# A change to a kernel

A Trainium2 kernel in raw Bass. Each change is traced through the code before it is run; then its result is given, and at the end why.

## The inputs

From the reference program:

~~~python
kernel_name = 'mk_conv_seq_d2_conv_nchw96_d1e003'
~~~

The reference program's inputs, by name, type and shape:

~~~text
x: float32 [16, 96, 64, 64]
L0_conv_fc1_w: float32 [96, 96]
L0_conv_fc1_b: float32 [96]
L0_conv_fc1_s: float32 [96]
L0_conv_fc1_t: float32 [96]
L0_conv_ew: float32 [192, 192]
L0_conv_eb: float32 [192]
L0_conv_es: float32 [192]
L0_conv_et: float32 [192]
L0_conv_fc2_w: float32 [96, 192]
L0_conv_fc2_b: float32 [96]
L0_conv_fc2_s: float32 [96]
L0_conv_fc2_t: float32 [96]
L1_conv_w1: float32 [576, 96]
L1_conv_g1: float32 [576]
L1_conv_b1: float32 [576]
L1_conv_m1: float32 [576]
L1_conv_v1: float32 [576]
L1_conv_wd: float32 [576, 1, 3, 3]
L1_conv_gd: float32 [576]
L1_conv_bd: float32 [576]
L1_conv_md: float32 [576]
L1_conv_vd: float32 [576]
L1_conv_w2: float32 [96, 576]
L1_conv_g2: float32 [96]
L1_conv_b2: float32 [96]
L1_conv_m2: float32 [96]
L1_conv_v2: float32 [96]
~~~

## The kernel

This version passes the check below. Parts that the changes do not touch are left out, as marked.

~~~python
import concourse.bass as bass
from concourse import mybir
from contextlib import ExitStack
B, C, H, W = 16, 96, 64, 64
WS = 8
NODES = WS * WS
O = 2 * C
KN = 8
HID = 576
FULL, HALF = HID // 128, HID % 128
PAIRS = (H // WS) * (W // WS) // 2
CHUNKS = H // WS
PPC = PAIRS // CHUNKS
CW = WS * W
STRIP = 16
STRIPS = H // STRIP
SLOTS = PAIRS // STRIPS
TAPS = 9
PADW = W + 2
ONE128 = 128
NPAIRS, NSTRIPS = B * PAIRS, B * STRIPS
def valid(v, n):
    return not isinstance(v, int) or 0 <= v < n
FC1_AT = {1: 0, 2: 1, 4: 2, 5: 3}
SSQ_AT = {2: 0, 3: 1, 5: 2, 6: 3}
NORMS_AT = 7
DIAG_AT = {8: 0, 10: 1, 11: 2, 12: 3}
INV_AT = {9: 0, 11: 1, 12: 2, 13: 3}
XN_AT = {10: 0, 12: 1, 13: 2, 14: 3}
# ... lines 30 to 35 left out
TAP_COUNTS = [5, 4, 4, 6, 4, 5, 6, 6]
ORDER = ('ssq', 'fc1', 'inv', 'fc2', 'w1', 'w2')
STORE_AT = {o + 1: q for o, q in W2_AT.items() if q % 2 == 1}
FIRST = [(g, k) for k in range(1, TAPS) for g in (0, 1)]
SECOND = [(g, k) for k in range(1, TAPS) for g in (2, 3, 4)]
TAP_AT = {2 + n: (FIRST + SECOND)[sum(TAP_COUNTS[:n]):sum(TAP_COUNTS[:n + 1])]
          for n in range(SLOTS)}
def w1_slot(gr, m):
    return next(o for o, parts in W1_AT.items() if (gr, m) in parts)
def due_in(table, b, p):
    found = []
    for o in sorted(table, reverse=True):
        if (p - o) % SLOTS == 0:
            k = (p - o) // SLOTS - 2
            if valid(STRIPS * b + k, NSTRIPS):
                found.append((o, k % STRIPS, STRIPS * b + k, table[o]))
    return found
def misc_jobs(b, p):
    jobs = []
# ... lines 55 to 73 left out
    jobs.sort(key=lambda job: ORDER.index(job[0]))
    return jobs
PART_STARTS = (0.25, 0.5, 0.75)
def part_of(jobs, part):
    return [k for k in range(len(jobs)) if sum(k >= f * len(jobs) for f in PART_STARTS) == part]
def jobs_in(b, upto=PAIRS):
    return sum(len(misc_jobs(b, p)) for p in range(16 if b < 0 else 0, upto))
PER_IMAGE = jobs_in(1)
BEFORE = {-1: 0, 0: jobs_in(-1)}
# ... lines 83 to 86 left out
def jobs_before(b):
    return BEFORE[b] if isinstance(b, int) else BEFORE[1] + (b - 1) * PER_IMAGE
def job_at(b, p, kind, which):
    n = 0
    for pp in range(16 if isinstance(b, int) and b < 0 else 0, PAIRS):
        for j in misc_jobs(b, pp):
            n += 1
            if pp == p and j[0] == kind and j[-1] == which:
                return jobs_before(b) + n
    raise AssertionError((b, p, kind, which))
def bank_of(b, p, k):
    if not isinstance(b, int):
        b = 1
    return (jobs_before(b) + jobs_in(b, p) + k) % 2
def when(b, p, ago):
    p -= ago
    return (b, p) if p >= 0 else (b - 1, p + PAIRS)
def tap_number(s, g, k):
    k -= 1
    return s * 5 * (TAPS - 1) + (2 * k + g if g < 2 else 2 * (TAPS - 1) + 3 * k + g - 2) + 1
def due(count):
    return not isinstance(count, int) or count > 0
def build(nc, x, p97, p128, rows97, consts, consts128, consts16, out):
    f32, f16, u32 = mybir.dt.float32, mybir.dt.float16, mybir.dt.uint32
    ALU, ACT, AX = mybir.AluOpType, mybir.ActivationFunctionType, mybir.AxisListType
    ctx = ExitStack()
    with ctx:
        def sb(name, shape, dt=f32):
            return ctx.enter_context(nc.sbuf_tensor(name, shape, dt))
        def pb(name, shape):
            return ctx.enter_context(nc.psum_tensor(name, shape, f32))
        def sem(name):
            return ctx.enter_context(nc.semaphore(name))
        w97 = sb("w97", [C + 1, P97])
        w128 = sb("w128", [128, P128])
        cst = sb("cst", [128, CF])
        ones = sb("ones", [C, 1])
        onesq = sb("onesq", [128, 4 * PPC, C + 1])
        eye128 = sb("eye128", [128, 128])
        c16 = sb("c16", [128, C16], f16)
        wVU = sb("wVU", [C + 1, 2, O])
        l0sc = sb("l0sc", [C, 2])
# ... lines 129 to 132 left out
        tmp2 = sb("tmp2", [C, 2])
        zrow = sb("zrow", [128, W])
        expo = sb("expo", [128, 1])
        def col97(k):
            return w97[0:C, k:k + 1]
        fc1T = w97[0:C, 0:C]
        w1T = w97[0:C, C:C + HID]
        V97 = C + HID
        fc2T = w128[:, 0:3 * C].rearrange("p (k c) -> p k c", k=3)
        w2T = w128[:, 3 * C:8 * C].rearrange("p (g c) -> p g c", g=5)
        wd = w128[:, 8 * C:8 * C + 45].rearrange("p (g k) -> p g k", g=5)
        bnp = w128[:, 8 * C + 45:8 * C + 85].rearrange("p (n g) -> p n g", n=8)
        o_ = 8 * C + 85
        fc2s_row, g2_row, v2_row = (w128[:, o_ + k * C:o_ + (k + 1) * C] for k in range(3))
        nbias = cst[:, 0:1]
        maskw = cst[:, 1:17].rearrange("p (win k) -> p win k", win=2)
        eye = cst[:, 81:81 + NODES]
        I2 = c16[:, 0:NODES]
        Imask = c16[:, 64:128]
        negI = c16[:, 192:256]
        LK = c16[0:32, 256:256 + KN * 128].rearrange("p (k m) -> p k m", k=KN)
        xin = sb("xin", [C, 2, 4 * CW])
        xres = sb("xres", [C, 4, CW])
        y = sb("y", [C + 1, CHUNKS, CW])
        xn = sb("xn", [C + 1, 4, CW])
        xs = sb("xs", [C + 1, 4, CW])
        ysq = sb("ysq", [C, 2, CW])
        ssq = sb("ssq", [128, 4 * PPC])
        clamped = sb("clamped", [128, 4 * PPC])
        inv = sb("inv", [128, 4 * PPC])
        sqn = sb("sqn", [128, 4 * PPC])
        diag = sb("diag", [128, 2, PPC, 128])
        invb = sb("invb", [C + 1, 2, CW])
        top8 = sb("top8", [128, 2, 8])
        idx = sb("idx", [128, 2, 8], u32)
        feat = sb("feat", [128, 2, 2, 2 * KN], f16)
        featT = sb("featT", [32, 2, NODES], f16)
        VU = sb("VU", [128, 2, 2, O])
        MV = sb("MV", [128, 2, 2, (KN + 1) * NODES])
        g = sb("g", [128, 2, 3, NODES, KN + 1])
        gflat = g[:, 0].rearrange("p c n k -> p (c n k)")
        c16f = gflat[:, 0:C16]
        r97 = g[0:C + 1, 1].rearrange("p c n k -> p (c n k)")[:, 0:3 * O]
        hid = sb("hid", [128, 2, PPC, 3, NODES])
        x1 = sb("x1", [C, H, W])
        hpad = sb("hpad", [128, 5, STRIP + 2, PADW])
        acc = sb("acc", [128, 2, 5, STRIP * W])
        res = sb("res", [C, 2, CW])
        pmisc = [pb(f"pmisc{k}", [128, 512]) for k in range(2)]
        pscore = pb("pscore", [128, 512])
        pself = pb("pself", [128, 512])
        pone = pb("pone", [128, KN, NODES])
        pvu = pb("pvu", [128, 512])
        pg = [pb(f"pg{k}", [128, 512]) for k in range(2)]
# ... lines 187 to 196 left out
        score_ready, top8_ready, idx_ready, a_ready, feat_ready = (sem(n) for n in (
            "score_ready", "top8_ready", "idx_ready", "a_ready", "feat_ready"))
        featT_ready, featT_evac, onehot_in, onehot_ready = (sem(n) for n in (
            "featT_ready", "featT_evac", "onehot_in", "onehot_ready"))
# ... lines 201 to 206 left out
        def image_loop(eng, image, tail):
            image(-1, 16, PAIRS)
            image(0, 0, PAIRS)
            with eng.Fori(1, B - 1) as b:
                image(b, 0, PAIRS)
            image(B - 1, 0, PAIRS)
            image(B, 0, tail)
        @block.sync
        def _(sp):
            xv = x.rearrange("b c row col -> b c (row col)")
            ov = out.rearrange("b c row col -> b c (row col)")
            def load_half(b, h):
                sp.dma_start(xin[:, h, :], xv[b, :, h * 4 * CW:(h + 1) * 4 * CW]).then_inc(xin_load[h], 16)
            def load_res(b, c):
                sp.dma_start(xres[:, c % 4, :], xv[b, :, c * CW:(c + 1) * CW]).then_inc(xres_load[c % 4], 16)
            sp.dma_start(w97[:, :], p97).then_inc(w97_load, 16)
            load_half(0, 0)
            sp.dma_start(w128[:, :], p128).then_inc(param_load, 16)
            sp.dma_start(r97[:, :], rows97).then_inc(param_load, 16)
            sp.dma_start(cst[:, :], consts).then_inc(param_load, 16)
            sp.dma_start(eye128[:, :], consts128).then_inc(param_load, 16)
            sp.dma_start(c16f[:, :], consts16).then_inc(param_load, 16)
            load_half(0, 1)
            def image(b, p0, p1):
                for p in range(p0, p1):
                    if p in (1, 8) and valid(b, B) and valid(b + 1, B):
                        h = p // 8
                        if due(count := CHUNKS * b + 4 * h + 4):
                            sp.wait_ge(ysq_ready, count)
                        sp.sem_inc(sp_passed, 1)
                        load_half(b + 1, h)
                    if isinstance(b, int) and b == -1 and p >= 28:
                        load_res(0, p - 28)
                    if p % 4 == 2:
                        bc, c = (b, (p - 6) // 4) if p >= 6 else (b - 1, CHUNKS - 1)
                        bl, cl = (bc, c + 4) if c < 4 else (bc + 1, c - 4)
                        if valid(bc, B) and valid(bl, B):
                            fb, fp = when(b, p, 1)
                            sp.wait_ge(misc_evac, job_at(fb, fp, "fc2", c))
                            sp.sem_inc(sp_passed, 1)
                            load_res(bl, cl)
                    for o, t, s, q in due_in(STORE_AT, b, p):
                        fb, fp = when(b, p, 1)
                        sp.wait_ge(misc_evac, job_at(fb, fp, "w2", q))
                        sp.sem_inc(sp_passed, 1)
                        c = 2 * t + q // 2
                        bs = b if p - o >= 2 * SLOTS else b - 1
                        sp.dma_start(ov[bs, :, c * CW:(c + 1) * CW], res[:, q // 2, :]).then_inc(
                            store_done[q // 2], 16)
            image_loop(sp, image, TAIL)
            for k in range(2):
                sp.wait_ge(store_done[k], 16 * NSTRIPS)
        @block.gpsimd
        def _(pool):
            pool.wait_ge(consts_ready, 2)
            def inverse_norms(b, p, bi, h):
                n = 2 * bi + h
                fb, fp = when(b, p, 1)
                if due(count := job_at(fb, fp, "ssq", 4 * h + 3)):
                    pool.wait_ge(misc_evac, count)
                if due(count := 4 * n):
                    pool.wait_ge(diag_ready, count)
                pool.sem_inc(pool_passed, 1)
                nc.gpsimd.tensor_scalar(clamped[:, :], ssq[:, :], 1e-24, None, ALU.max).then_inc(pool_step, 1)
                pool.wait_ge(pool_step, 3 * n + 1)
                nc.gpsimd.tensor_tensor(inv[:, :], clamped[:, :], expo[:, 0:1].to_broadcast([128, 4 * PPC]),
                                        ALU.pow).then_inc(pool_step, 1)
                pool.wait_ge(pool_step, 3 * n + 2)
                nc.gpsimd.tensor_tensor(sqn[:, :], ssq[:, :], inv[:, :], ALU.mult).then_inc(pool_step, 1)
                pool.wait_ge(pool_step, 3 * n + 3)
                if due(count := 4 * n):
                    pool.wait_ge(xn_ready, count)
                pool.sem_inc(pool_passed, 1)
                nc.gpsimd.tensor_scalar(onesq[:, :, C], sqn[:, :], -0.5, None, ALU.mult).then_inc(inv_ready, 1)
            def stationary_copy(bi, c):
                pool.wait_ge(xn_ready, CHUNKS * bi + c + 1)
                if due(count := PPC * (CHUNKS * bi + c - 3)):
                    pool.wait_ge(score_ready, count)
                pool.sem_inc(pool_passed, 1)
                nc.gpsimd.tensor_copy(xs[0:C, c % 4, :], xn[0:C, c % 4, :]).then_inc(xs_ready, 1)
            def image(b, p0, p1):
                for p in range(p0, p1):
                    h = 1 if p < 16 else 0
                    bi = b if h else b + 1
                    if p % 16 == NORMS_AT and valid(bi, B):
                        inverse_norms(b, p, bi, h)
                    if p % 16 in XN_AT and valid(bi, B):
                        stationary_copy(bi, 4 * h + XN_AT[p % 16])
            image_loop(pool, image, TAIL)
        @block.tensor
        def _(pe):
            def shared_job(b, p, k, job):
                n = jobs_before(b) + jobs_in(b if isinstance(b, int) else 1, p) + k
                if due(count := n - 1):
                    pe.wait_ge(misc_evac, count)
                ps = pmisc[bank_of(b, p, k)]
                kind = job[0]
                if kind == "fc1":
                    bi, c = job[1:]
                    if c % 4 == 0:
                        if due(count := 16 * (bi + 1)):
                            pe.wait_ge(xin_load[c // 4], count)
                    last = nc.tensor.matmul(ps[0:C, :], fc1T, xin[:, c // 4, (c % 4) * CW:(c % 4 + 1) * CW],
                                            start=True, stop=True)
                elif kind == "ssq":
                    bi, c = job[1:]
                    if due(count := CHUNKS * bi + c + 1):
                        pe.wait_ge(ysq_ready, count)
                    for j in range(PPC):
                        last = nc.tensor.matmul(ps[:, j:j + 1], ysq[:, c % 2, j * 128:(j + 1) * 128], ones[:, :],
                                                start=True, stop=True)
                elif kind == "inv":
                    bi, c = job[1:]
                    if due(count := CHUNKS * bi + c + 1):
                        pe.wait_ge(diag_ready, count)
                    for j in range(PPC):
                        last = nc.tensor.matmul(ps[0:C + 1, j * 128:(j + 1) * 128], onesq[:, (c % 4) * PPC + j, :],
                                                diag[:, c % 2, j, :], start=True, stop=True)
                elif kind == "fc2":
                    bc, c = job[1:]
                    if due(count := PAIRS * bc + PPC * (c + 1)):
                        pe.wait_ge(hid_ready, count)
                    hc = hid[:, c % 2]
                    pw = ps[0:C, :].rearrange("p (q win n) -> p q win n", q=PPC, win=2)
# ... lines 331 to 333 left out
                    nc.tensor.matmul(ps[0:C, :].rearrange("p (q n) -> p q n", q=PPC), fc2T[:, 0, :],
                                     hc[:, :, 0:2, :].rearrange("p q win n -> p q (win n)"), start=False, stop=False)
                    pe.wait_ge(xres_load[c % 4], 16 * (2 * bc + c // 4 + 1))
                    last = nc.tensor.matmul(ps[0:C, :].rearrange("p (win row col) -> p win row col", win=WS, row=WS),
                                            eye128[0:C, 0:C],
                                            xres[:, c % 4, :].rearrange("p (row win col) -> p win row col", row=WS,
                                                                        win=WS), start=False, stop=True)
                elif kind == "w1":
                    t, s, (gr, m) = job[1:]
                    if gr == 0 and m == 0:
                        c = min(2 * t + 2, CHUNKS - 1)
                        fb, fp = when(b, p, w1_slot(0, 0) + (3 if c % 2 == 0 else 7))
                        pe.wait_ge(misc_evac, job_at(fb, fp, "fc2", c))
                    top = STRIP * t - 1
                    if gr < FULL:
                        r0, r1 = 6 * m, 6 * m + 6
                        lo, hi = max(top + r0, 0), min(top + r1, H)
                        o = (lo - top - r0) * W
                        last = nc.tensor.matmul(ps[:, o:o + (hi - lo) * W], w1T[:, gr * 128:(gr + 1) * 128],
                                                x1[:, lo:hi, :], start=True, stop=True)
                    else:
                        for u in range(2):
                            first = top + 8 * u + 5 * m
                            lo, hi = max(first, 0), min(first + 5, H)
                            o = (lo - first) * W
                            last = nc.tensor.matmul(ps[64 * u:64 * u + 64, o:o + (hi - lo) * W],
                                                    w1T[:, FULL * 128:HID], x1[:, lo:hi, :], start=True, stop=True)
                else:
                    t, s, q = job[1:]
                    par = t % 2
                    if q == 0:
                        if due(count := 5 * (s + 1)):
                            pe.wait_ge(relu_done, count)
                    for gr in range(FULL):
                        nc.tensor.matmul(ps[0:C, 0:4 * W], w2T[:, gr, :], acc[:, par, gr, q * 4 * W:(q + 1) * 4 * W],
                                         start=(gr == 0), stop=False)
                    u = 64 * (q // 2)
                    nc.tensor.matmul(ps[0:C, 0:4 * W], w2T[u:u + 64, FULL, :],
                                     acc[u:u + 64, par, FULL, (q % 2) * 4 * W:(q % 2 + 1) * 4 * W],
                                     start=False, stop=False)
                    row = STRIP * t + 4 * q
                    last = nc.tensor.matmul(ps[0:C, 0:4 * W], eye128[0:C, 0:C], x1[:, row:row + 4, :],
                                            start=False, stop=True)
                last.then_inc(misc_ready, 1)
            def pair(p):
                p %= PAIRS
                return p // PPC, (p % PPC) * 128
            def scores(b, P, p):
                c, o = pair(p)
                if o == 0:
                    if due(count := CHUNKS * b + p // PPC + 1):
                        pe.wait_ge(xs_ready, count)
                if due(count := P):
                    pe.wait_ge(idx_ready, count)
                S = pscore[:, 0:NODES]
                for w in range(2):
                    at = slice(o + 64 * w, o + 64 * w + 64)
                    nc.tensor.matmul(S[64 * w:64 * w + 64, :], xs[:, c % 4, at], xn[:, c % 4, at], start=True, stop=False)
                for w in range(2):
                    last = nc.tensor.matmul(S[64 * w:64 * w + 64, :], Imask, negI, start=False, stop=True)
                last.then_inc(score_ready, 1)
            def feature_transpose(P, p):
                if due(count := P + 1):
                    pe.wait_ge(feat_ready, count)
                if due(count := P - 2):
                    pe.wait_ge(self_gelu, count)
                if due(count := P):
                    pe.wait_ge(featT_evac, count)
                nc.tensor.matmul(pself[0:32, 256:320], feat[:, p % 2].rearrange("p f n -> p (f n)"), I2,
                                 start=True, stop=True).then_inc(featT_ready, 1)
            def expand(P, p):
                if due(count := P + 1):
                    pe.wait_ge(featT_evac, count)
                if due(count := P):
                    pe.wait_ge(onehot_ready, count)
                for k in range(KN):
                    last = nc.tensor.matmul(pone[:, k, :], LK[:, k, :], featT[:, p % 2, :], start=True, stop=True)
                last.then_inc(onehot_in, 1)
            def values(P, p):
                c, o = pair(p)
                if due(count := P):
                    pe.wait_ge(vu_evac, count)
                for w in range(2):
                    nodes = y[:, c, o + NODES * w:o + NODES * (w + 1)]
                    for k in range(2):
                        h = 64 * (w ^ k)
                        last = nc.tensor.matmul(pvu[h:h + 64, O * w:O * (w + 1)], nodes, wVU[:, k, :], start=True,
                                                stop=True)
                last.then_inc(vu_ready, 1)
            def gather(P, p, part):
                n = 3 * P + part
                if due(count := n - 1):
                    pe.wait_ge(gelu_done, count)
                ps = pg[(3 * p + part) % 2]
                r = p % 2
                cols = [MV[:, r, w, 0:KN * NODES] for w in range(2)]
                if part < 2:
                    last = nc.tensor.matmul(ps[:, :], VU[:, r, part, 0:ONE128], cols[part], start=True, stop=True)
                else:
                    for w in range(2):
                        last = nc.tensor.matmul(ps[64 * w:64 * w + 64, :], VU[:, r, w, ONE128:O], cols[w],
                                                start=True, stop=True)
                last.then_inc(gather_ready, 1)
            def gather_self(P, p):
                r = p % 2
                pe.wait_ge(featT_evac, P + 3 if not isinstance(P, int) else min(P + 3, NPAIRS))
                for w in range(2):
                    nc.tensor.matmul(pself[:, 64 * w:64 * w + 64], VU[:, r, w, 0:ONE128], MV[:, r, w, KN * NODES:],
                                     start=True, stop=True)
                for w in range(2):
                    last = nc.tensor.matmul(pself[64 * w:64 * w + 64, 128:192], VU[:, r, w, ONE128:O],
                                            MV[:, r, w, KN * NODES:], start=True, stop=True)
                last.then_inc(self_ready, 1)
            pe.wait_ge(consts_ready, 1)
            def image(b, p0, p1):
                for p in range(p0, p1):
                    P = PAIRS * b + p
                    if isinstance(b, int) and b == -1 and p == 16 + NORMS_AT:
                        pe.wait_ge(consts_ready, 2)
                    jobs = misc_jobs(b, p)
                    if valid(P + 3, NPAIRS):
                        scores(b, P + 3, p + 3)
                    if valid(P, NPAIRS):
                        if due(count := P + 1):
                            pe.wait_ge(onehot_ready, count)
                        if due(count := P + 1):
                            pe.wait_ge(vu_evac, count)
                        gather(P, p, 0)
                    for k in part_of(jobs, 0):
                        shared_job(b, p, k, jobs[k])
                    if valid(P + 1, NPAIRS):
                        expand(P + 1, p + 1)
                    if valid(P + 2, NPAIRS):
                        feature_transpose(P + 2, p + 2)
                    if valid(P, NPAIRS):
                        gather(P, p, 1)
                    for k in part_of(jobs, 1):
                        shared_job(b, p, k, jobs[k])
                    if valid(P + 1, NPAIRS):
                        values(P + 1, p + 1)
                    if valid(P, NPAIRS):
                        gather(P, p, 2)
                    for k in part_of(jobs, 2):
                        shared_job(b, p, k, jobs[k])
                    if valid(P, NPAIRS):
                        gather_self(P, p)
                    for k in part_of(jobs, 3):
                        shared_job(b, p, k, jobs[k])
            image_loop(pe, image, TAIL)
        @block.scalar
        def _(act):
            def shared_evac(b, p, k, job):
                n = jobs_before(b) + jobs_in(b if isinstance(b, int) else 1, p) + k
                ps = pmisc[bank_of(b, p, k)]
                kind = job[0]
                act.wait_ge(misc_ready, n + 1)
                if kind == "fc1":
# ... lines 491 to 493 left out
                    if due(count := CHUNKS * (bi - 1) + c + 1):
                        act.wait_ge(xn_ready, count)
                    src = ps[0:C, :].rearrange("p (row win col) -> p row win col", row=WS, win=WS)
                    dst = y[0:C, c, :].rearrange("p (win row col) -> p row win col", win=WS, row=WS)
                    nc.scalar.activation(dst, src, ACT.Identity, bias=l0sc[:, 0:1],
                                         scale=col97(V97 + 1)).then_inc(misc_evac, 1)
                    act.wait_ge(misc_evac, n + 1)
                    nc.scalar.activation(ysq[:, c % 2, :], y[0:C, c, :], ACT.Square).then_inc(ysq_ready, 1)
                elif kind == "ssq":
                    bi, c = job[1:]
# ... lines 504 to 506 left out
                    nc.scalar.activation(ssq[:, (c % 4) * PPC:(c % 4 + 1) * PPC], ps[:, 0:PPC],
                                         ACT.Copy).then_inc(misc_evac, 1)
                elif kind == "inv":
                    bi, c = job[1:]
                    if due(count := CHUNKS * bi + c - 1):
                        act.wait_ge(xn_ready, count)
                    nc.scalar.activation(invb[:, c % 2, :], ps[0:C + 1, :], ACT.Copy).then_inc(misc_evac, 1)
                elif kind == "fc2":
                    bc, c = job[1:]
# ... lines 516 to 518 left out
                elif kind == "w1":
# ... lines 520 to 536 left out
                    else:
# ... lines 538 to 542 left out
                        else:
# ... lines 544 to 546 left out
                            for u in range(2):
# ... lines 548 to 552 left out
                                last = nc.scalar.activation(
                                    hpad[h:h + 64, gr, r0:r1, 1:W + 1],
                                    ps[h:h + 64, o:o + (r1 - r0) * W].rearrange("p (row col) -> p row col", col=W),
                                    ACT.Relu, bias=sh[h:h + 64, :], scale=sc[h:h + 64, :])
                            last.then_inc(misc_evac, 1)
                else:
                    t, s, q = job[1:]
                    cc = q // 2
                    if q % 2 == 0:
                        if due(count := 16 * s):
                            act.wait_ge(store_done[cc], count)
                    nc.scalar.activation(res[:, cc, (q % 2) * 4 * W:(q % 2 + 1) * 4 * W], ps[0:C, 0:4 * W],
                                         ACT.Identity, bias=sc2[:, 1:2]).then_inc(misc_evac, 1)
            def featT_copy(P, p):
                act.wait_ge(featT_ready, P + 1)
                if due(count := P - 1):
                    act.wait_ge(onehot_in, count)
                nc.scalar.activation(featT[:, p % 2, :], pself[0:32, 256:320], ACT.Copy).then_inc(featT_evac, 1)
            def feature_square(P, p):
                act.wait_ge(a_ready, P + 1)
                nc.scalar.activation(feat[:, p % 2, 1, :], feat[:, p % 2, 0, :], ACT.Square).then_inc(feat_ready, 1)
            def onehot(P, p):
                act.wait_ge(onehot_in, P + 1)
                if due(count := P - 1):
                    act.wait_ge(self_ready, count)
                for w in range(2):
                    h = 64 * w
                    last = nc.scalar.activation(MV[h:h + 64, p % 2, w, 0:KN * NODES].rearrange("p (n k) -> p n k", k=KN),
                                                pone[h:h + 64, :, :].rearrange("p k n -> p n k"), ACT.Relu,
                                                bias=nbias[h:h + 64, :], scale=1.0)
                last.then_inc(onehot_ready, 1)
            def vu_copy(P, p):
                act.wait_ge(vu_ready, P + 1)
                r = p % 2
                nc.scalar.activation(VU[:, r, :, :], pvu[:, 0:2 * O].rearrange("p (win o) -> p win o", win=2),
                                     ACT.Copy).then_inc(vu_evac, 1)
            def gelu(P, p, part):
                act.wait_ge(gather_ready, 3 * P + part + 1)
                if part == 0:
                    if due(count := P - 1):
                        act.wait_ge(hid_ready, count)
                nc.scalar.activation(g[:, p % 2, part, :, 0:KN],
                                     pg[(3 * p + part) % 2][:, :].rearrange("p (n k) -> p n k", k=KN),
                                     ACT.Gelu).then_inc(gelu_done, 1)
            def gelu_self(P, p):
                act.wait_ge(self_ready, P + 1)
                nc.scalar.activation(g[:, p % 2, :, :, KN],
                                     pself[:, 0:192].rearrange("p (c n) -> p c n", c=3),
                                     ACT.Gelu).then_inc(self_gelu, 1)
            def tap0(b, p, o, t, gr):
                m = 2 if gr < FULL else 1
                fb, fp = when(b, p, o - w1_slot(gr, m))
                act.wait_ge(misc_evac, job_at(fb, fp, "w1", (gr, m)))
                rows = STRIP if gr < FULL else STRIP // 2
                nc.scalar.activation(acc[:, t % 2, gr, 0:rows * W].rearrange("p (row col) -> p row col", col=W),
                                     hpad[:, gr, 0:rows, 0:W], ACT.Copy, scale=wd[:, gr, 0:1]).then_inc(tap0_done, 1)
            def relu2(s, par, gr):
                if due(count := tap_number(s, gr, TAPS - 1)):
                    act.wait_ge(tap_done, count)
                n = STRIP * W if gr < FULL else STRIP * W // 2
                nc.scalar.activation(acc[:, par, gr, 0:n], acc[:, par, gr, 0:n], ACT.Relu,
                                     bias=shd[:, gr:gr + 1], scale=scd[:, gr:gr + 1]).then_inc(relu_done, 1)
            def diagonals(bi, c):
                act.wait_ge(inv_ready, 2 * bi + c // 4 + 1)
                for j in range(PPC):
                    k = (c % 4) * PPC + j
                    last = nc.scalar.activation(diag[:, c % 2, j, :], eye128[:, :], ACT.Copy, scale=inv[:, k:k + 1])
                last.then_inc(diag_ready, 1)
# ... lines 621 to 625 left out
            def image(b, p0, p1):
                for p in range(p0, p1):
                    P = PAIRS * b + p
                    if isinstance(b, int) and b == -1 and p == 16 + NORMS_AT:
                        act.wait_ge(consts_ready, 2)
                    jobs = misc_jobs(b, p)
                    h = 1 if p < 16 else 0
                    bi = b if h else b + 1
                    if valid(P, NPAIRS):
                        gelu(P, p, 0)
                    for k in part_of(jobs, 0):
                        shared_evac(b, p, k, jobs[k])
                    for o, t, s, groups in due_in(TAP0_AT, b, p):
                        for gr in groups:
                            tap0(b, p, o, t, gr)
                    if valid(P + 1, NPAIRS):
                        onehot(P + 1, p + 1)
                    if valid(P + 2, NPAIRS):
                        featT_copy(P + 2, p + 2)
                    if valid(P, NPAIRS):
                        gelu(P, p, 1)
                    for k in part_of(jobs, 1):
                        shared_evac(b, p, k, jobs[k])
                    if p % 16 in DIAG_AT and valid(bi, B):
                        diagonals(bi, 4 * h + DIAG_AT[p % 16])
                    if valid(P + 1, NPAIRS):
                        vu_copy(P + 1, p + 1)
                    if valid(P, NPAIRS):
                        gelu(P, p, 2)
                    if valid(P + 3, NPAIRS):
                        feature_square(P + 3, p + 3)
                    for k in part_of(jobs, 2):
                        shared_evac(b, p, k, jobs[k])
                    if valid(P, NPAIRS):
                        gelu_self(P, p)
                    for k in part_of(jobs, 3):
                        shared_evac(b, p, k, jobs[k])
                    for o, t, s, groups in due_in(TAP0_LATE, b, p):
                        for gr in groups:
                            tap0(b, p, o, t, gr)
                    for _, t, s, groups in due_in(RELU2_AT, b, p):
                        for gr in groups:
                            relu2(s, t % 2, gr)
            image_loop(act, image, TAIL)
        @block.vector
        def _(dve):
            steps = [0]
            def step(ins):
                steps[0] += 1
                ins.then_inc(dve_setup, 1)
                dve.wait_ge(dve_setup, steps[0])
            nc.vector.memset(ones[:, :], 1.0)
            nc.vector.memset(y[C:C + 1, :, :], 1.0)
            nc.vector.memset(xs[C:C + 1, :, :], 1.0)
            dve.wait_ge(w97_load, 16)
            for k, v in ((0, V97), (1, V97 + 3)):
                step(nc.vector.tensor_tensor(l0sc[:, k:k + 1], col97(v), col97(v + 1), ALU.mult))
                step(nc.vector.tensor_tensor(l0sc[:, k:k + 1], l0sc[:, k:k + 1], col97(v + 2), ALU.add))
            dve.sem_inc(consts_ready, 1)
            nc.vector.memset(hpad[:, :, :, 0:1], 0.0)
            nc.vector.memset(hpad[:, :, :, W + 1:PADW], 0.0)
            nc.vector.memset(zrow[:, :], 0.0)
            nc.vector.memset(expo[:, :], -0.5)
            nc.vector.memset(onesq[:, :, :], 1.0)
            dve.wait_ge(param_load, 80)
            EPS = 1e-5
            nc.vector.tensor_scalar(bn[:, 0, :], bnp[:, 3, :], EPS, None, ALU.add).then_inc(bn_sqrt_in, 1)
            nc.vector.tensor_scalar(bn[:, 1, :], bnp[:, 7, :], EPS, None, ALU.add).then_inc(bn_sqrt_in, 1)
            nc.vector.tensor_scalar(tmp2[:, 0:1], col97(V97 + 9), EPS, None, ALU.add).then_inc(bn_sqrt_in, 1)
            nc.vector.tensor_scalar(v2_row, v2_row, EPS, None, ALU.add).then_inc(bn_sqrt_in, 1)
            step(nc.vector.tensor_copy(c16[:, :], c16f[:, :]))
            for r in range(2):
                for w in range(2):
                    v, u = 64 * w, 64 * (1 - w)
                    nc.vector.tensor_copy(MV[v:v + 64, r, w, KN * NODES:], eye[v:v + 64, :])
                    nc.vector.tensor_copy(MV[u:u + 64, r, w, KN * NODES:], eye[u:u + 64, :])
                    step(nc.vector.tensor_copy(MV[u:u + 64, r, w, 0:KN * NODES].rearrange("p (n k) -> p n k", k=KN),
                                               eye[u:u + 64, :].unsqueeze(2).to_broadcast([64, NODES, KN])))
            es = r97[:, 0:O]
            step(nc.vector.tensor_tensor(wVU[:, 1, :], r97[:, O:2 * O], r97[:, 2 * O:3 * O], ALU.subtract))
            step(nc.vector.tensor_tensor(wVU[:, 1, :], wVU[:, 1, :], es, ALU.mult))
            step(nc.vector.tensor_tensor(wVU[:, 0, :], r97[:, 2 * O:3 * O], es, ALU.mult))
            step(nc.vector.tensor_tensor(wVU[C:C + 1, 1, :], wVU[C:C + 1, 1, :],
                                         w97[C:C + 1, 0:O], ALU.add))
            dve.wait_ge(bn_sqrt_out, 3)
            step(nc.vector.reciprocal(bn[:, 0:2, :], bn[:, 0:2, :]))
            step(nc.vector.reciprocal(tmp2[:, 0:1], tmp2[:, 0:1]))
            for k, (sc, sh) in enumerate(((sc1, sh1), (scd, shd))):
                step(nc.vector.tensor_tensor(sc[:, :], bnp[:, 4 * k, :], bn[:, k, :], ALU.mult))
                step(nc.vector.tensor_tensor(sh[:, :], bnp[:, 4 * k + 2, :], sc[:, :], ALU.mult))
                step(nc.vector.tensor_tensor(sh[:, :], bnp[:, 4 * k + 1, :], sh[:, :], ALU.subtract))
            step(nc.vector.reciprocal(v2_row, v2_row))
            step(nc.vector.tensor_tensor(g2_row, g2_row, v2_row, ALU.mult))
            step(nc.vector.tensor_tensor(fc2T, fc2T, fc2s_row.unsqueeze(1).to_broadcast([128, 3, C]), ALU.mult))
            step(nc.vector.tensor_tensor(w2T, w2T, g2_row.unsqueeze(1).to_broadcast([128, 5, C]), ALU.mult))
            step(nc.vector.tensor_tensor(sc2[:, 0:1], col97(V97 + 6), tmp2[:, 0:1], ALU.mult))
            step(nc.vector.tensor_tensor(sc2[:, 1:2], col97(V97 + 8), sc2[:, 0:1], ALU.mult))
            nc.vector.tensor_tensor(sc2[:, 1:2], col97(V97 + 7), sc2[:, 1:2], ALU.subtract).then_inc(consts_ready, 1)
            def largest(P, p):
                if due(count := P + 1):
                    dve.wait_ge(score_ready, count)
                dve.sem_inc(dve_passed, 1)
                nc.vector.max(top8[:, p % 2, :], pscore[:, 0:NODES]).then_inc(top8_ready, 1)
            def indices(P, p):
                r = p % 2
                if due(count := P + 1):
                    dve.wait_ge(top8_ready, count)
                dve.sem_inc(dve_passed, 1)
                nc.vector.max_index(idx[:, r, :], top8[:, r, :], pscore[:, 0:NODES]).then_inc(idx_ready, 1)
            def feature_a(P, p):
                r = p % 2
                if due(count := P + 1):
                    dve.wait_ge(idx_ready, count)
                if due(count := P - 1):
                    dve.wait_ge(featT_ready, count)
                nc.vector.scalar_tensor_tensor(out=feat[:, r, 0, :].rearrange("p (win k) -> p win k", win=2),
                                               in0=idx[:, r, :].unsqueeze(1).to_broadcast([128, 2, KN]),
                                               scalar=-32.0, in1=maskw, op0=ALU.add, op1=ALU.mult).then_inc(a_ready, 1)
            def normalise(b, p, bi, c):
                fb, fp = when(b, p, 1)
                if due(count := job_at(fb, fp, "inv", c)):
                    dve.wait_ge(misc_evac, count)
                if due(count := PPC * (CHUNKS * bi + c - 3)):
                    dve.wait_ge(score_ready, count)
                if due(count := CHUNKS * bi + c - 3):
                    dve.wait_ge(xs_ready, count)
                nc.vector.tensor_tensor(xn[:, c % 4, :], y[:, c, :], invb[:, c % 2, :], ALU.mult).then_inc(xn_ready, 1)
            def maxima(P, p):
                c, j, r = (p % PAIRS) // PPC, p % PPC, p % 2
                if due(count := P + 1):
                    dve.wait_ge(self_gelu, count)
                nc.vector.tensor_reduce(hid[:, c % 2, j, :, :], g[:, r], op=ALU.max, axis=AX.X).then_inc(hid_ready, 1)
            def tap(s, sp_, gr, k):
                dy, dx = k // 3, k % 3
                n = STRIP if gr < FULL else STRIP // 2
                src = hpad[:, gr, dy:dy + n, dx:dx + W]
                dst = acc[:, sp_, gr, 0:n * W].rearrange("p (row col) -> p row col", col=W)
                wk = wd[:, gr, k:k + 1]
                if k == 1:
                    dve.wait_ge(tap0_done, 5 * s + gr + 1)
                else:
                    dve.wait_ge(tap_done, tap_number(s, gr, k - 1))
                nc.vector.scalar_tensor_tensor(out=dst, in0=src, scalar=wk, in1=dst, op0=ALU.mult,
                                               op1=ALU.add).then_inc(tap_done, 1)
            def image(b, p0, p1):
                for p in range(p0, p1):
                    P = PAIRS * b + p
# ... lines 773 to 778 left out
                    if new:
                        largest(P + 3, p + 3)
                    if p % 16 in XN_AT and valid(bi, B):
                        normalise(b, p, bi, 4 * h + XN_AT[p % 16])
                    for a in taps[2:3]:
# ... lines 784 to 788 left out
                    if new:
                        feature_a(P + 3, p + 3)
                    if valid(P - 1, NPAIRS):
                        maxima(P - 1, p - 1)
                    for a in taps[4:]:
                        tap(*a)
            image_loop(dve, image, TAIL)
TAIL = SLOTS + max(STORE_AT) + 1
P97 = C + HID + 12
P128 = 11 * C + 45 + 40
CF = 81 + NODES
C16 = 256 + KN * 128
def kernel(**inputs):
    import numpy as np
    import concourse.bacc as bacc
    from concourse.bass_utils import run_bass_kernel_spmd as run
    f = {k: np.ascontiguousarray(v) for k, v in inputs.items()}
    def l0(n):
        return f["L0_conv_" + n]
    def l1(n):
        return f["L1_conv_" + n]
    def grouped(v):
        v = v.reshape(HID, -1)
        full = v[:FULL * 128].reshape(FULL, 128, -1).transpose(1, 0, 2)
        half = np.concatenate([v[FULL * 128:]] * 2, 0)[:, None, :]
        return np.concatenate([full, half], 1)
    p97 = np.zeros((C + 1, P97), np.float32)
    p97[:C, :C] = l0("fc1_w").T
    p97[:C, C:C + HID] = l1("w1").T
    p97[C, :O] = l0("et")
    names = [l0("fc1_b"), l0("fc1_s"), l0("fc1_t"), l0("fc2_b"), l0("fc2_s"), l0("fc2_t"),
             l1("g2"), l1("b2"), l1("m2"), l1("v2")]
    for k, v in enumerate(names):
        p97[:C, C + HID + k] = v
    fc2T = l0("fc2_w").T
    zeros = np.zeros((O - ONE128, C), np.float32)
    p128 = np.concatenate([
        fc2T[:ONE128], np.concatenate([fc2T[ONE128:], zeros], 0), np.concatenate([zeros, fc2T[ONE128:]], 0),
        grouped(l1("w2").T).reshape(128, -1), grouped(l1("wd")).reshape(128, -1),
    ] + [grouped(l1(n)).reshape(128, 5) for n in ("g1", "b1", "m1", "v1", "gd", "bd", "md", "vd")]
        + [np.broadcast_to(v, (128, C)) for v in (l0("fc2_s"), l1("g2"), l1("v2"))], 1)
    ewT = l0("ew").T
    rows97 = np.zeros((C + 1, 3 * O), np.float32)
    rows97[:, :O] = l0("es")
    rows97[:C, O:2 * O] = ewT[:C]
    rows97[C, O:2 * O] = l0("eb")
    rows97[:C, 2 * O:] = ewT[C:]
    j = np.arange(128) % NODES - 32
    eye = np.eye(NODES, dtype=np.float32)
    cst = np.zeros((128, CF), np.float32)
    cst[:, 0] = 1 - j * j
    cst[:64, 1:9] = 1
    cst[64:, 9:17] = 1
    cst[:, 17:81] = 1
    cst[:, 81:] = np.concatenate([eye, eye], 0)
    c16 = np.zeros((128, C16), np.float32)
    c16[:, 0:64] = np.concatenate([eye, eye], 0)
    c16[:64, 64:192] = np.concatenate([eye, eye], 1)
    c16[:64, 192:256] = -8 * eye
    lk = np.zeros((2, 2, KN, KN, 2, NODES), np.float32)
    for w in range(2):
# ... lines 850 to 856 left out
    args = [nc.dram_tensor(f"in_{n}_dram", a.shape, mybir.dt.from_np(a.dtype), kind="ExternalInput").ap()
            for n, a in arrays.items()]
    out = nc.dram_tensor("out_0_dram", f["x"].shape, mybir.dt.float32, kind="ExternalOutput").ap()
# ... lines 860 to 863 left out
~~~

## The check

Each version is built for the chip and then run in the instruction-level simulator with its race detector on. The run must end, and the outputs must be finite and agree with the reference within bounds. A version can fail by a data race, a semaphore race, a deadlock, NaN or inf, wrong values, a read of memory that it has not written, or a refusal by the build. The simulator fills memory that was never written with NaN and refuses most reads of bytes that still belong to an earlier tile.

## Change 1, to the kernel above

~~~diff
--- before.py
+++ after.py
@@ -139,10 +139,10 @@
         w1T = w97[0:C, C:C + HID]
         V97 = C + HID
         fc2T = w128[:, 0:3 * C].rearrange("p (k c) -> p k c", k=3)
-        w2T = w128[:, 3 * C:8 * C].rearrange("p (g c) -> p g c", g=5)
-        wd = w128[:, 8 * C:8 * C + 45].rearrange("p (g k) -> p g k", g=5)
-        bnp = w128[:, 8 * C + 45:8 * C + 85].rearrange("p (n g) -> p n g", n=8)
-        o_ = 8 * C + 85
+        w2T = w128[:, 3 * C:9 * C].rearrange("p (g c) -> p g c", g=6)
+        wd = w128[:, 9 * C:9 * C + 45].rearrange("p (g k) -> p g k", g=5)
+        bnp = w128[:, 9 * C + 45:9 * C + 85].rearrange("p (n g) -> p n g", n=8)
+        o_ = 9 * C + 85
         fc2s_row, g2_row, v2_row = (w128[:, o_ + k * C:o_ + (k + 1) * C] for k in range(3))
         nbias = cst[:, 0:1]
         maskw = cst[:, 1:17].rearrange("p (win k) -> p win k", win=2)
@@ -150,7 +150,7 @@
         I2 = c16[:, 0:NODES]
         Imask = c16[:, 64:128]
         negI = c16[:, 192:256]
-        LK = c16[0:32, 256:256 + KN * 128].rearrange("p (k m) -> p k m", k=KN)
+        LK = c16[:, 256:256 + KN * 128].rearrange("p (k m) -> p k m", k=KN)
         xin = sb("xin", [C, 2, 4 * CW])
         xres = sb("xres", [C, 4, CW])
         y = sb("y", [C + 1, CHUNKS, CW])
@@ -165,8 +165,8 @@
         invb = sb("invb", [C + 1, 2, CW])
         top8 = sb("top8", [128, 2, 8])
         idx = sb("idx", [128, 2, 8], u32)
-        feat = sb("feat", [128, 2, 2, 2 * KN], f16)
-        featT = sb("featT", [32, 2, NODES], f16)
+        feat = sb("feat", [128, 2, 128], f16)
+        featT = sb("featT", [128, 2, NODES], f16)
         VU = sb("VU", [128, 2, 2, O])
         MV = sb("MV", [128, 2, 2, (KN + 1) * NODES])
         g = sb("g", [128, 2, 3, NODES, KN + 1])
@@ -367,9 +367,8 @@
                     for gr in range(FULL):
                         nc.tensor.matmul(ps[0:C, 0:4 * W], w2T[:, gr, :], acc[:, par, gr, q * 4 * W:(q + 1) * 4 * W],
                                          start=(gr == 0), stop=False)
-                    u = 64 * (q // 2)
-                    nc.tensor.matmul(ps[0:C, 0:4 * W], w2T[u:u + 64, FULL, :],
-                                     acc[u:u + 64, par, FULL, (q % 2) * 4 * W:(q % 2 + 1) * 4 * W],
+                    nc.tensor.matmul(ps[0:C, 0:4 * W], w2T[:, FULL + q // 2, :],
+                                     acc[:, par, FULL, (q % 2) * 4 * W:(q % 2 + 1) * 4 * W],
                                      start=False, stop=False)
                     row = STRIP * t + 4 * q
                     last = nc.tensor.matmul(ps[0:C, 0:4 * W], eye128[0:C, 0:C], x1[:, row:row + 4, :],
@@ -399,7 +398,7 @@
                     pe.wait_ge(self_gelu, count)
                 if due(count := P):
                     pe.wait_ge(featT_evac, count)
-                nc.tensor.matmul(pself[0:32, 256:320], feat[:, p % 2].rearrange("p f n -> p (f n)"), I2,
+                nc.tensor.matmul(pself[:, 256:320], feat[:, p % 2, :], I2,
                                  start=True, stop=True).then_inc(featT_ready, 1)
             def expand(P, p):
                 if due(count := P + 1):
@@ -434,12 +433,16 @@
                         last = nc.tensor.matmul(ps[64 * w:64 * w + 64, :], VU[:, r, w, ONE128:O], cols[w],
                                                 start=True, stop=True)
                 last.then_inc(gather_ready, 1)
-            def gather_self(P, p):
+            def self_full(P, p):
                 r = p % 2
+                if due(count := P):
+                    pe.wait_ge(self_gelu, count)
                 pe.wait_ge(featT_evac, P + 3 if not isinstance(P, int) else min(P + 3, NPAIRS))
                 for w in range(2):
                     nc.tensor.matmul(pself[:, 64 * w:64 * w + 64], VU[:, r, w, 0:ONE128], MV[:, r, w, KN * NODES:],
                                      start=True, stop=True)
+            def self_half(P, p):
+                r = p % 2
                 for w in range(2):
                     last = nc.tensor.matmul(pself[64 * w:64 * w + 64, 128:192], VU[:, r, w, ONE128:O],
                                             MV[:, r, w, KN * NODES:], start=True, stop=True)
@@ -469,16 +472,16 @@
                         gather(P, p, 1)
                     for k in part_of(jobs, 1):
                         shared_job(b, p, k, jobs[k])
+                    for k in part_of(jobs, 2) + part_of(jobs, 3):
+                        shared_job(b, p, k, jobs[k])
+                    if valid(P, NPAIRS):
+                        self_full(P, p)
                     if valid(P + 1, NPAIRS):
                         values(P + 1, p + 1)
                     if valid(P, NPAIRS):
                         gather(P, p, 2)
-                    for k in part_of(jobs, 2):
-                        shared_job(b, p, k, jobs[k])
                     if valid(P, NPAIRS):
-                        gather_self(P, p)
-                    for k in part_of(jobs, 3):
-                        shared_job(b, p, k, jobs[k])
+                        self_half(P, p)
             image_loop(pe, image, TAIL)
         @block.scalar
         def _(act):
@@ -567,10 +570,10 @@
                 act.wait_ge(featT_ready, P + 1)
                 if due(count := P - 1):
                     act.wait_ge(onehot_in, count)
-                nc.scalar.activation(featT[:, p % 2, :], pself[0:32, 256:320], ACT.Copy).then_inc(featT_evac, 1)
+                nc.scalar.activation(featT[:, p % 2, :], pself[:, 256:320], ACT.Copy).then_inc(featT_evac, 1)
             def feature_square(P, p):
                 act.wait_ge(a_ready, P + 1)
-                nc.scalar.activation(feat[:, p % 2, 1, :], feat[:, p % 2, 0, :], ACT.Square).then_inc(feat_ready, 1)
+                nc.scalar.activation(feat[:, p % 2, 2 * KN:4 * KN], feat[:, p % 2, 0:2 * KN], ACT.Square).then_inc(feat_ready, 1)
             def onehot(P, p):
                 act.wait_ge(onehot_in, P + 1)
                 if due(count := P - 1):
@@ -648,18 +651,15 @@
                         shared_evac(b, p, k, jobs[k])
                     if p % 16 in DIAG_AT and valid(bi, B):
                         diagonals(bi, 4 * h + DIAG_AT[p % 16])
+                    for k in part_of(jobs, 2) + part_of(jobs, 3):
+                        shared_evac(b, p, k, jobs[k])
                     if valid(P + 1, NPAIRS):
                         vu_copy(P + 1, p + 1)
+                    if valid(P + 3, NPAIRS):
+                        feature_square(P + 3, p + 3)
                     if valid(P, NPAIRS):
                         gelu(P, p, 2)
-                    if valid(P + 3, NPAIRS):
-                        feature_square(P + 3, p + 3)
-                    for k in part_of(jobs, 2):
-                        shared_evac(b, p, k, jobs[k])
-                    if valid(P, NPAIRS):
                         gelu_self(P, p)
-                    for k in part_of(jobs, 3):
-                        shared_evac(b, p, k, jobs[k])
                     for o, t, s, groups in due_in(TAP0_LATE, b, p):
                         for gr in groups:
                             tap0(b, p, o, t, gr)
@@ -685,6 +685,7 @@
             nc.vector.memset(hpad[:, :, :, 0:1], 0.0)
             nc.vector.memset(hpad[:, :, :, W + 1:PADW], 0.0)
             nc.vector.memset(zrow[:, :], 0.0)
+            nc.vector.memset(feat[:, :, :], 0.0)
             nc.vector.memset(expo[:, :], -0.5)
             nc.vector.memset(onesq[:, :, :], 1.0)
             dve.wait_ge(param_load, 80)
@@ -717,7 +718,7 @@
             step(nc.vector.reciprocal(v2_row, v2_row))
             step(nc.vector.tensor_tensor(g2_row, g2_row, v2_row, ALU.mult))
             step(nc.vector.tensor_tensor(fc2T, fc2T, fc2s_row.unsqueeze(1).to_broadcast([128, 3, C]), ALU.mult))
-            step(nc.vector.tensor_tensor(w2T, w2T, g2_row.unsqueeze(1).to_broadcast([128, 5, C]), ALU.mult))
+            step(nc.vector.tensor_tensor(w2T, w2T, g2_row.unsqueeze(1).to_broadcast([128, 6, C]), ALU.mult))
             step(nc.vector.tensor_tensor(sc2[:, 0:1], col97(V97 + 6), tmp2[:, 0:1], ALU.mult))
             step(nc.vector.tensor_tensor(sc2[:, 1:2], col97(V97 + 8), sc2[:, 0:1], ALU.mult))
             nc.vector.tensor_tensor(sc2[:, 1:2], col97(V97 + 7), sc2[:, 1:2], ALU.subtract).then_inc(consts_ready, 1)
@@ -738,7 +739,7 @@
                     dve.wait_ge(idx_ready, count)
                 if due(count := P - 1):
                     dve.wait_ge(featT_ready, count)
-                nc.vector.scalar_tensor_tensor(out=feat[:, r, 0, :].rearrange("p (win k) -> p win k", win=2),
+                nc.vector.scalar_tensor_tensor(out=feat[:, r, 0:2 * KN].rearrange("p (win k) -> p win k", win=2),
                                                in0=idx[:, r, :].unsqueeze(1).to_broadcast([128, 2, KN]),
                                                scalar=-32.0, in1=maskw, op0=ALU.add, op1=ALU.mult).then_inc(a_ready, 1)
             def normalise(b, p, bi, c):
@@ -795,7 +796,7 @@
             image_loop(dve, image, TAIL)
 TAIL = SLOTS + max(STORE_AT) + 1
 P97 = C + HID + 12
-P128 = 11 * C + 45 + 40
+P128 = 12 * C + 45 + 40
 CF = 81 + NODES
 C16 = 256 + KN * 128
 def kernel(**inputs):
@@ -822,9 +823,12 @@
         p97[:C, C + HID + k] = v
     fc2T = l0("fc2_w").T
     zeros = np.zeros((O - ONE128, C), np.float32)
+    w2T = np.ascontiguousarray(l1("w2").T)
+    w2G = [w2T[k * 128:(k + 1) * 128] for k in range(FULL)]
+    w2G += [np.concatenate([w2T[FULL * 128:], zeros], 0), np.concatenate([zeros, w2T[FULL * 128:]], 0)]
     p128 = np.concatenate([
         fc2T[:ONE128], np.concatenate([fc2T[ONE128:], zeros], 0), np.concatenate([zeros, fc2T[ONE128:]], 0),
-        grouped(l1("w2").T).reshape(128, -1), grouped(l1("wd")).reshape(128, -1),
+        np.concatenate(w2G, 1), grouped(l1("wd")).reshape(128, -1),
     ] + [grouped(l1(n)).reshape(128, 5) for n in ("g1", "b1", "m1", "v1", "gd", "bd", "md", "vd")]
         + [np.broadcast_to(v, (128, C)) for v in (l0("fc2_s"), l1("g2"), l1("v2"))], 1)
     ewT = l0("ew").T
~~~

### Trace

1. The hunks in order.
- `w128` views: `w2T` grows from 5 to 6 groups; `wd`, `bnp`, `o_` move by C = 96 columns.
- `LK` spans all 128 partitions of `c16` instead of 32.
- `feat` becomes [128, 2, 128], `featT` [128, 2, 64], both f16.
- The w2 job's half matmul contracts over 128 partitions with `w2T[:, FULL + q // 2, :]`.
- `feature_transpose` writes `pself[:, 256:320]` on 128 partitions.
- `gather_self` splits into `self_full` (new wait on `self_gelu` at P) and `self_half` (carries `self_ready`).
- PE order: job parts 2 and 3 follow part 1, then `self_full`, `values`, `gather` 2, `self_half`.
- `featT_copy` and `feature_square` take the new shapes.
- ACT order: evacuations of parts 2 and 3 precede `vu_copy`; then `feature_square`, `gelu` 2, `gelu_self`.
- DVE: new memset of `feat`; `w2T` scale over 6 groups; `feature_a` output view.
- `P128` = 12C + 85; the host builds `w2G`.

2. Parameter layout. Host columns: fc2 3C, `w2G` 6C, `wd` 45, eight vectors 40, three rows 3C, in total 12·96 + 85 = 1237 = `P128`. Views: `wd` 864:909, `bnp` 909:949, rows 949:1237. HID − 512 = 64 rows and `zeros` is (192 − 128, 96), so both padded groups are [128, 96]. The layout agrees.

3. The w2 half matmul. For q = 0, 1 group 4 holds weights on partitions 0:64 and zeros below; for q = 2, 3 group 5 is the reverse, which matches the old u = 64·(q//2). Are the other 64 partitions of `acc` written, or NaN? `tap0`, `tap` and `relu2` write `acc[:, par, gr, 0:n]` on all 128 partitions, with n = 512 for group 4. The columns read are 0:256 or 256:512. The wait `relu_done` ≥ 5(s+1) at q = 0 covers group 4, and the previous version read both halves across the four q. Zero times a finite value adds nothing.

4. `feat`. Columns 0:16 come from `feature_a`, 16:32 from `feature_square`, the same order as the old `(f n)`. Columns 32:128 come only from the new memset. Is the memset ordered before its users? It has no increment, but `step(nc.vector.tensor_copy(c16...))` and later steps make DVE wait on `dve_setup`, and the last setup instruction increments `consts_ready`; the Trainium skill (PSUM — Partial Sum Buffer) gives the VectorE queue as strict FIFO. The first `feature_a` comes after those waits. PE waits `consts_ready` ≥ 2 at b = −1, p = 23, before its first transpose at p = 30, and ACT has the same wait. The neighbouring memsets touch `zrow` and `expo`, which are different bytes.

5. The transpose and `expand`. The stationary operand is [128, 128] f16, the moving operand `I2` [128, 64], the output 128 × 64 fp32 inside the one `pself` bank. Rows 32:128 of the output are zero. `featT_copy` casts them to f16 in SBUF, a legal ScalarE operand. `LK` rows 32:128: `c16` starts as `np.zeros((128, C16))` and the whole tile is loaded and copied, so the rows are defined. The lines that fill `lk` are left out. Those rows multiply zeros in any case. `featT` already reserved its bytes on all partitions; total growth is about 0.8 KiB per partition, and the space total cannot be formed.

6. Bank `pself`, now touched on all quadrants by five users. PE slot p issues FT(P+2), `self_full`(P), `self_half`(P). ACT slot p reads with `featT_copy`(P+2) and `gelu_self`(P).
- FT(P+2) waits `self_gelu` ≥ P, so `gelu_self`(P−1) is complete, and `featT_evac` ≥ P+2, so copy(P+1) is complete.
- copy(P+2) waits `featT_ready` ≥ P+3. That follows `self_half`(P−1), since the Trainium skill (TensorE: Matmul & The Clock Gate) states that matmuls complete in program order.
- `self_full`(P) waits `featT_evac` ≥ P+3, so copy(P+2) is complete; `self_half` follows it.
- `gelu_self`(P) waits `self_ready` ≥ P+1; the next PE write, FT(P+3), waits `self_gelu` ≥ P+1.
- First trips: FT(0) at P = −2 has no wait due, FT(1) waits `featT_evac` ≥ 1, and FT(2) waits ≥ 2.
- Last trips: P = 510 and 511 issue no FT, and `featT_evac` caps at 512; the new `self_gelu` ≥ 511 guards `self_full`(511).
All these matmuls use start=True, stop=True over 128 contraction rows, so no group is cleared midway and no row tiles differ.

7. `VU` slots. `values`(P+1) used to precede `gather_self`(P); `vu_copy`(P+1) writes slot (p+1)%2, last read by `self_half`(P−1) in the previous slot. `vu_ready` ≥ P+2 comes from a later matmul, so that read is complete. `self_half`(P) reads slot p%2, covered by `vu_evac` ≥ P+1 at the top of the slot. `onehot` still waits `self_ready`, which sits on the last reader of `MV`.

8. Deadlock within a slot. PE order: gather 0, jobs 0, expand, FT, gather 1, jobs 1–3, `self_full`, `values`, gather 2, `self_half`. ACT order: gelu 0, evac 0, onehot, copy, gelu 1, evac 1, diagonals, evac 2–3, `vu_copy`, square, gelu 2, `gelu_self`. The two orders match. Job n waits for evacuation n−2, earlier on ACT. Gather 2 needs `gelu_done` ≥ 3P+1, from gelu 0. An inv job for chunk 0 falls at p%16 = 9 with its diagonal at 8; chunks 1 to 3 fall at 11, 12, 13 with diagonals at 10, 11, 12, always one slot earlier. `feature_square`(P+3) needs `largest`, `indices`, `feature_a` on DVE, ahead of which stand `normalise` (an evacuation of the previous slot) and taps. None of the printed DVE waits needs gelu 2 or `gelu_self` of slot p: `maxima`(P−1) needs `self_gelu` ≥ P, from slot p−1.

9. Evacuations moved earlier. An inv evacuation waits `xn_ready` ≥ 8bi + c − 1: chunk 3 at slot 13 needs `normalise` of chunk 1, slot 12. Chunk 2 at slot 12 needs chunk 0, slot 10. The fc2 job waits `hid_ready`, produced by `maxima` of an earlier pair; `maxima`(P−1) depends only on slot p−1 ACT work and on `feature_a`(P+3), whose `scores` open PE's slot. Do earlier fc1 evacuations overwrite `y[c]` before `values` reads it? With b > 0, fc1 for chunks 0..3 of image b+1 runs at p = 17, 18, 20, 21, while `values`(P+1) reads chunks 4 and 5; at p = 1, 2, 4, 5 it writes chunks 4..7 while chunks 0 and 1 are read. The chunks are disjoint. The job tables and several waits in `misc_jobs`, `shared_evac` and the DVE `image` are left out. Job numbering and bank parity do not change, and the evacuations keep their order after that slot's `tap0` of `TAP0_AT` and before `TAP0_LATE`.

10. `feature_square`(P+3) writes slot (p+1)%2, last read by FT(P+1); `feature_a` waits `featT_ready` ≥ P+2 before it raises `a_ready`, which orders the write.

11. Weighing. No printed line yields a race, a cycle, an unwritten read or a wrong value. The riskiest new access is the 128-partition write and read of `pself[:, 256:320]` beside the split self matmuls; `featT_evac` ≥ P+3 in `self_full` and `self_gelu` in `feature_transpose` close it. The residual risks are SBUF space and waits in omitted lines. The forecast is a pass.

Verdict before the run: it passes the check (chance of passing: 80 in 100).

### Result

The version passed the check. It also gave the right result on a Trainium2 chip.

## Why change 1 passed

A near version failed with a data race:

~~~text
PsumBankConflict: PSUM bank conflict (core 0): PE WRITE(pself) and the earlier Activation READ(pself) both use PSUM bank 3, partitions 0-31, and nothing orders them: the earlier instruction is Activation instruction #7671 and engine PE is only synchronized with Activation instructions through #7670.
Prior Instruction I-9688 : ACT Activation wait:S[self_ready]>=511 out=[dt.float32@g_set+8:[[3456, 128], [9, 192]]] in=[dt.float32@pself_set:[[512, 128], [1, 192]], 0, 1, 0] func=ActivationFunctionType.Gelu  update:S[self_gelu]++1
[cut]
~~~

From that version to this one:

~~~diff
--- before.py
+++ after.py
@@ -436,4 +436,6 @@
             def self_full(P, p):
                 r = p % 2
+                if due(count := P):
+                    pe.wait_ge(self_gelu, count)
                 pe.wait_ge(featT_evac, P + 3 if not isinstance(P, int) else min(P + 3, NPAIRS))
                 for w in range(2):
~~~

The weak place is `self_full`, whose matmuls write `pself[:, 0:128]` while `gelu_self`(P−1) may still read `pself[:, 0:192]`. The rule is in the message and in the Trainium skill (PSUM — Partial Sum Buffer): two engines on one bank and quadrant need a semaphore between them.

Through P = 509, `feature_transpose`(P+2) waits for `self_gelu` ≥ P earlier in the slot. NPAIRS is 512, so slots 510 and 511 issue no transpose, and the `featT_evac` wait is capped at 512, already met in slot 509. In the original kernel `gather(P, p, 2)` preceded `gather_self` and waited for `gelu_done` ≥ 3P+1, an activation queued after `gelu_self`(P−1). The change puts `self_full` ahead of that gather, and `pe.wait_ge(self_gelu, count)` replaces the lost order.

The near version lacks that line. Its message names the Gelu that waits for `self_ready` ≥ 511, which is `gelu_self`(510). The write's own line is cut from the message, but it is `self_full`(511): the only other later write to `pself`, `self_half`(511), follows `gather(P, p, 2)`, whose wait for `gelu_done` ≥ 1534 is met by an activation queued after `gelu_self`(510). `gather(P, p, 1)` waits for `gelu_done` ≥ 1533, gelu part 2 of pair 510, likely #7670, directly before #7671. Slot 510 was likely ordered by a shared job's `misc_evac` wait; those tables are left out. The near version on a chip: not run.

The trace in hindsight. Step 6 decided it: it found that P = 510 and 511 issue no transpose and that the new `self_gelu` ≥ 511 guards `self_full`(511). One statement in step 6 is false: "FT(0) at P = −2 has no wait due"; `feature_transpose`(0) waits for `feat_ready` ≥ 1. Step 11 credits `featT_evac` and the wait in `feature_transpose`, which do not order the last two slots; the wait in `self_full` does. Step 5 rested on the left-out `lk` lines and an unformed space total, steps 8 and 9 on left-out parts of `misc_jobs`, `shared_evac` and the DVE `image`. The pass settles the SBUF space and shows no deadlock or reported race from those lines.

To carry over. When a PSUM write moves earlier in the PE order, list the waits it now precedes and recheck its order against the bank's previous reader. Do this for the last trips too, where `valid` guards drop the stages whose waits order the steady state.
